# A change to a kernel

A Trainium2 kernel in raw Bass. Each change is traced through the code before it is run; then its result is given, and at the end why.

## The inputs

From the reference program:

~~~python
kernel_name = 'mk_macaron_d1_jaxref_r8_fdc081'
_drawn_inputs = setup_inputs
def setup_inputs(seed: int=0):
    np.random.seed(seed)
    _w = jnp.asarray
    def _L0_attn_setup():
        import jax, jax.numpy as jnp
        import numpy as np
        EMBED_DIM = 128
        NUM_HEADS = 16
        HEAD_DIM = EMBED_DIM // NUM_HEADS
        MASKED = True
        key = jax.random.key(seed)
        ks = jax.random.split(key, 9)
        B, S, E = (4, 256, EMBED_DIM)
        sc = 1.0 / np.sqrt(E)
        return {'x': jax.random.normal(ks[0], (B, S, E), jnp.float32), 'wq': jax.random.normal(ks[1], (E, E), jnp.float32) * sc, 'bq': jax.random.normal(ks[2], (E,), jnp.float32) * 0.02, 'wk': jax.random.normal(ks[3], (E, E), jnp.float32) * sc, 'bk': jax.random.normal(ks[4], (E,), jnp.float32) * 0.02, 'wv': jax.random.normal(ks[5], (E, E), jnp.float32) * sc, 'bv': jax.random.normal(ks[6], (E,), jnp.float32) * 0.02, 'wo': jax.random.normal(ks[7], (E, E), jnp.float32) * sc, 'bo': jax.random.normal(ks[8], (E,), jnp.float32) * 0.02}
    _L0_attn_in = _L0_attn_setup()
    def _L0_ffn_setup():
        import jax, jax.numpy as jnp
        import numpy as np
        N_EXP = 8
        TOP_K = 2
        CAPACITY_FACTOR = 1.25
        key = jax.random.key(seed)
        ks = jax.random.split(key, 5)
        B, T, D = (4, 128, 128)
        H = 4 * D
        E = N_EXP
        x = jax.random.normal(ks[0], (B, T, D), jnp.float32)
        gate_w = jax.random.normal(ks[1], (D, E), jnp.float32) * 0.02
        c_fc = jax.random.normal(ks[2], (E, D, H), jnp.float32) * 0.02
        fc_bias = jnp.zeros((E, 1, H), jnp.float32)
        c_proj = jax.random.normal(ks[3], (E, H, D), jnp.float32) * 0.02
        proj_bias = jnp.zeros((E, 1, D), jnp.float32)
        return dict(x=x, gate_w=gate_w, c_fc=c_fc, fc_bias=fc_bias, c_proj=c_proj, proj_bias=proj_bias)
    _L0_ffn_in = _L0_ffn_setup()
    _d = {'L0_attn_x': _L0_attn_in['x'], 'L0_attn_wq': _L0_attn_in['wq'], 'L0_attn_bq': _L0_attn_in['bq'], 'L0_attn_wk': _L0_attn_in['wk'], 'L0_attn_bk': _L0_attn_in['bk'], 'L0_attn_wv': _L0_attn_in['wv'], 'L0_attn_bv': _L0_attn_in['bv'], 'L0_attn_wo': _L0_attn_in['wo'], 'L0_attn_bo': _L0_attn_in['bo'], 'L0_ffn_gate_w': _L0_ffn_in['gate_w'], 'L0_ffn_c_fc': _L0_ffn_in['c_fc'], 'L0_ffn_fc_bias': _L0_ffn_in['fc_bias'], 'L0_ffn_c_proj': _L0_ffn_in['c_proj'], 'L0_ffn_proj_bias': _L0_ffn_in['proj_bias']}
    _x0 = _d['L0_attn_x']
    _d['L0_attn_x'] = jax.random.normal(jax.random.fold_in(jax.random.key(seed), 1), (4, 1024, 128), dtype=_x0.dtype)
    del _x0
    return _d
def setup_inputs(seed=0):
    import zlib
    import numpy as np
    out = dict(_drawn_inputs(seed))
    spreads = {'L0_ffn_fc_bias': (0.0, 0.452), 'L0_ffn_proj_bias': (0.0, 0.1)}
    factors = {'L0_attn_bq': 8.0, 'L0_attn_bk': 8.0, 'L0_attn_bo': 2.694}
    for name, (base, spread) in spreads.items():
        noise = np.random.default_rng([zlib.crc32(name.encode()), seed]).standard_normal(out[name].shape)
        drawn = base * np.exp(spread * noise) if base else spread * noise
        out[name] = jnp.asarray(drawn.astype(out[name].dtype))
    for name, factor in factors.items():
        out[name] = (out[name] * factor).astype(out[name].dtype)
    return out
~~~

## The kernel

This version passes the check below. Parts that the changes do not touch are left out, as marked.

~~~python
import concourse.bass as bass
from concourse import mybir
from contextlib import ExitStack
def macaron_block_kernel(nc, x, wq, bq, wk, bk, wv, bv, wo, bo, gate_w, c_fc, fc_bias, c_proj, proj_bias, out):
    f32, bf16, i32 = mybir.dt.float32, mybir.dt.bfloat16, mybir.dt.int32
    ALU, ACT, AX = mybir.AluOpType, mybir.ActivationFunctionType, mybir.AxisListType
    P = 128
    B, S, D = x.shape
    N = B * S
    E, _, F = c_fc.shape
    FB = F // P
    T = S // P
    NT = N // P
    NH, DH = 16, D // 16
    TOPK = 2
    CAP = int(1.25 * N * TOPK / E)
    CT = CAP // P
    EPS = 1e-5
    NEG = -3.0e38
    ROW = D + 4
    C_ID, C_P0, C_P1 = D, D + 1, D + 2
    SKIP = 1.0e6
    HS = 4
    NG = NH // HS
# ... lines 25 to 30 stand in the diff
    UNITS = [(1, k) for k in range(T)] + [(0, k) for k in range(T // 2)]
    NU = len(UNITS)
    UNITS_LAST = UNITS[T:] + UNITS[:T]
    def units_of(last):
        return UNITS_LAST if last else UNITS
    def second_from(last):
        return T // 2 if last else T
    def unit_queries(u, last=False):
        hf, kb = units_of(last)[u]
        q0 = max(hf * HALF, kb * P)
        return q0, (hf + 1) * HALF - q0
    MASKED = [u for u in range(NU) if UNITS[u][1] * P >= UNITS[u][0] * HALF]
    MASKED_LAST = [u for u in range(NU) if UNITS_LAST[u][1] * P >= UNITS_LAST[u][0] * HALF]
    def masked_of(last):
        return MASKED_LAST if last else MASKED
    HB = T // 2
    M_COLS = 10
    M_DIAG = 6
# ... lines 49 to 54 left out
        for _, segs, row, col in full:
            for pair in range(2):
                MUNITS.append((hf, pair, segs, row, col, False))
        for segs, row, col in ends:
# ... lines 59 to 77 left out
    SLOT = {use: i % 3 for i, use in enumerate(RING)}
# ... lines 79 to 113 left out
    PRO = ["x_t0", "q0", "k0", "v0", "x_t1", "q1", "k1", "v1", ("max1", 0)]
    FIRST_USES, MID_USES, LAST_USES = bank_uses(True, False), bank_uses(False, False), bank_uses(False, True)
# ... lines 116 to 123 left out
    q_stack = nc.dram_tensor("q_stack", [B * NH * KS, S], bf16, kind="Internal").ap()
    k_stack = nc.dram_tensor("k_stack", [B * NH * KS, S], bf16, kind="Internal").ap()
    max_rows = nc.dram_tensor("max_rows", [2 * 3 * HS, HALF], bf16, kind="Internal").ap()
    whole = ExitStack()
    with whole:
# ... lines 129 to 132 left out
        def sem(name):
            return whole.enter_context(nc.semaphore(name))
        sb = maker(whole)
        two_banks = [whole.enter_context(nc.psum_tensor(f"banks{i}", [P, 2, 512], f32)) for i in range(4)]
        bank = [two_banks[i // 2][:, i % 2, :] for i in range(8)]
        ident = sb("ident", [P, P])
        identb = sb("identb", [P, P], bf16)
        before = sb("before", [P, P], bf16)
# ... lines 141 to 146 left out
        tok_id = sb("tok_id", [P, T])
        slot_of = sb("slot_of", [P, CT])
        sign = sb("sign", [P, T, TOPK])
        slot0 = sb("slot0", [P, T, TOPK])
        taken = sb("taken", [P, TOPK, E])
        firsts = sb("firsts", [P, E])
        seconds = sb("seconds", [P, E])
        total = sb("total", [P, E])
        is_first = sb("is_first", [P, E, CT])
        is_used = sb("is_used", [P, E, CT])
        window = sb("window", [P, E], i32)
        y_row = sb("y_row", [P, NT + T, TOPK], i32)
        y_w = sb("y_w", [P, NT, TOPK])
        e_base = sb("e_base", [P, E])
        iota_i = sb("iota_i", [P, 64], i32)
        iota_w = sb("iota_w", [P, P + E * CT], i32)
        wqT, wkT, wvT, woT = (sb(n, [P, P]) for n in ("wqT", "wkT", "wvT", "woT"))
        bq_c, bk_c = sb("bq_c", [P, 1]), sb("bk_c", [P, 1])
# ... lines 165 to 170 stand in the diff
        stat = sb("stat", [P, T, 6])
        mv = sb("mv", [P, T, 2])
        var_e = sb("var_e", [P, T])
        rstd = sb("rstd", [P, T])
        neg_mean = sb("neg_mean", [P, T])
        shift = sb("shift", [P, T])
        xT = sb("xT", [P, S])
        lg = sb("lg", [P, T, E])
        lg2 = sb("lg2", [P, T, E])
        eq = sb("eq", [P, T, E])
        cand = sb("cand", [P, T, E])
        top = sb("top", [P, T, TOPK])
        chosen = sb("chosen", [P, T, TOPK])
        hot = sb("hot", [P, T, TOPK, E], bf16)
        gap = sb("gap", [P, T])
        eg = sb("eg", [P, T])
        es = sb("es", [P, T])
        ranks = sb("ranks", [P, T, TOPK, E])
# ... lines 189 to 192 left out
        scattered = [sem("scattered")]
        rows_free = sem("rows_free")
        r_stat, r_rstd, r_shift, r_rows, r_hot, r_exp, r_idx, r_chain = (
            sem(n) for n in ("r_stat", "r_rstd", "r_shift", "r_rows", "r_hot", "r_exp", "r_idx", "r_chain"))
        passed = sem("passed")
# ... lines 198 to 211 left out
        class Steps:
            def __init__(self, eng, s, base, total):
                self.eng, self.s, self.base, self.total, self.k = eng, s, base, total, 0
            def __call__(self, ins):
                ins.then_inc(self.s, 1)
                self.k += 1
                self.eng.wait_ge(self.s, self.base + self.k)
# ... lines 219 to 226 left out
        def router_moments(dve, base):
            wait_apart(dve, r_chain, base + 1)
# ... lines 229 to 231 left out
            dve.wait_ge(r_chain, base + 2)
# ... lines 233 to 260 left out
        def router_top2(dve, lb, base, evac, evac_n):
            step = Steps(dve, r_chain, base, ROUTER_STEPS - 2)
# ... lines 263 to 267 left out
            def one_hot(l, k):
                wide = top[:, :, k:k + 1].broadcast_to([P, T, E])
# ... lines 270 to 272 left out
                return nc.vector.tensor_tensor(hot[:, :, k, :], place[:], chosen[:, :, k:k + 1].broadcast_to([P, T, E]),
# ... lines 274 to 276 left out
        def router_second(step):
            def one_hot(l, k):
                wide = top[:, :, k:k + 1].broadcast_to([P, T, E])
# ... lines 280 to 282 left out
                return nc.vector.tensor_tensor(hot[:, :, k, :], place[:], chosen[:, :, k:k + 1].broadcast_to([P, T, E]),
                                               ALU.is_equal)
            step(nc.vector.scalar_tensor_tensor(lg2[:], hot[:, :, 0, :], NEG, lg[:], ALU.mult, ALU.add))
# ... lines 286 to 301 left out
        def router_rank(rb, evac, step):
            W = TOPK * E
            tk = taken[:].rearrange("p k e -> p (k e)")
            step(nc.vector.tensor_tensor(ranks[:].rearrange("p t k e -> p t (k e)"),
                                         rb[:, 0:T * W].rearrange("p (t w) -> p t w", w=W),
                                         tk[:, None, :].broadcast_to([P, T, W]), ALU.add))
# ... lines 308 to 313 left out
        def router_places(step):
            nc.vector.tensor_scalar(over[:], rank[:], float(CAP), SKIP, ALU.is_ge, ALU.mult)
# ... lines 316 to 333 left out
        def router_windows(dve, s, at):
# ... lines 335 to 339 left out
            nc.vector.tensor_tensor(is_first[:], slot_of[:, None, :].broadcast_to([P, E, CT]),
                                    firsts[:, :, None].broadcast_to([P, E, CT]), ALU.is_lt).then_inc(s, 1)
            dve.wait_ge(s, at + 2)
            nc.vector.tensor_tensor(is_used[:], slot_of[:, None, :].broadcast_to([P, E, CT]),
                                    total[:, :, None].broadcast_to([P, E, CT]), ALU.is_lt).then_inc(s, 1)
# ... lines 345 to 349 left out
        def experts(tag, dest):
            rows_ld = [sem(f"rows_ld{tag}{i}") for i in range(2)]
            w_ld = [sem(f"w_ld{tag}{i}") for i in range(2)]
            t_full, t_evac, h_full, h_done, y_full, y_done, y_ready, added, e_chain = (
                sem(f"{n}{tag}") for n in ("t_full", "t_evac", "h_full", "h_done", "y_full", "y_done", "y_ready",
                                           "added", "e_chain"))
            with ExitStack() as part:
# ... lines 357 to 372 left out
                def _(sp):
# ... lines 374 to 378 left out
                    def load_weights(e, q):
# ... lines 380 to 384 left out
                        sp.dma_start(bpj[q][:], proj_bias.rearrange("e o d -> (e o) d")[bass.ds(e, 1), :]
                                     .broadcast_to([P, D])).then_inc(w_ld[q], 16)
# ... lines 387 to 444 left out
                def _(act):
                    def gelus(h, q):
                        e = 2 * h + q
                        for cc, (t0, n) in enumerate(CHUNKS):
# ... lines 449 to 459 left out
                def _(dve):
# ... lines 461 to 484 left out
                    def weighted(e, q, cc):
# ... lines 486 to 490 left out
                        nc.vector.tensor_tensor(y, y_bank[par][:, 0:n * P].rearrange("p (t d) -> p t d", d=D),
                                                bpj[q][:, None, :].broadcast_to([P, n, D]), ALU.add).then_inc(y_done, 1)
                        dve.wait_ge(y_done, c + 1)
                        nc.vector.tensor_tensor(y, y, pw[:, t0:t0 + n, None].broadcast_to([P, n, D]),
# ... lines 495 to 514 left out
                def _(pool):
                    def send(h, q):
                        e = 2 * h + q
                        wait_apart(pool, added, e * CT * 16)
                        for cc, (t0, n) in enumerate(CHUNKS):
                            wait_apart(pool, y_ready, NC * e + cc + 1)
                            for t in range(t0, t0 + n):
                                nc.gpsimd.indirect_dma_start(
                                    dest, bass.IndirectOffsetOnAxis(ap=ids[q][:, t:t + 1], axis=0), ys[q][:, t, :],
                                    None, bounds_check=N - 1, oob_is_err=False, compute_op=ALU.add).then_inc(added, 16)
                    pairs(nc.gpsimd, E // 2, send)
                    wait_apart(pool, added, E * CT * 16)
        U = NT // 2
        SLOTS = E * CT
        W = TOPK * E
        s_w, s_gate, s_zero = (sem(n) for n in ("s_w", "s_gate", "s_zero"))
        s_iota, s_const, s_cdve, s_wt = (sem(n) for n in ("s_iota", "s_const", "s_cdve", "s_wt"))
        x_ld = [sem(f"x_ld{i}") for i in range(B)]
        (x_stat, x_mom, x_pow, x_rstd, xt_full, xt_evac, lg_full, lg_done, hot_ok, gap_ok, exp_ok, rk_full, place_ok,
         a_eq, a_num, b_hot, table_full, slot_ok, d_chain) = (
            sem(n) for n in ("x_stat", "x_mom", "x_pow", "x_rstd", "xt_full", "xt_evac", "lg_full", "lg_done", "hot_ok",
                             "gap_ok", "exp_ok", "rk_full", "place_ok", "a_eq", "a_num", "b_hot", "table_full", "slot_ok",
                             "d_chain"))
        got = [[sem(f"got{i}{g}") for g in range(NC)] for i in range(2)]
# ... lines 539 to 545 stand in the diff
            sb1 = maker(part)
            wraw = sb1("wraw", [P, 4, P])
            braw = sb1("braw", [E * FB, P])
            xin = [sb1(f"xin{i}", [P, T, D]) for i in range(B)]
            xrow = [sb1(f"xrow{i}", [P, T, D]) for i in range(B)]
            xT1 = [sb1(f"xT1{i}", [P, S]) for i in range(2)]
            st1 = sb1("st1", [P, NT, 6])
            mv1 = sb1("mv1", [P, NT, 2])
            var1, rs1, nm1, sh1 = (sb1(n, [P, NT]) for n in ("var1", "rs1", "nm1", "sh1"))
            place1 = sb1("place1", [P, U, E])
            lgs, lgs2, eqs, cands = (sb1(n, [P, U, E]) for n in ("lgs", "lgs2", "eqs", "cands"))
            top1, chosen1, rank1, pos1 = (sb1(n, [P, NT, TOPK]) for n in ("top1", "chosen1", "rank1", "pos1"))
            hot1 = sb1("hot1", [P, NT, TOPK, E], bf16)
            gap1, eg1, es1, pr1, p21, fsel = (sb1(n, [P, NT]) for n in ("gap1", "eg1", "es1", "pr1", "p21", "fsel"))
            rks = sb1("rks", [P, U, W])
            fs1 = sb1("fs1", [P, NT, E])
            taken1 = [sb1(f"taken1{i}", [P, W]) for i in range(3)]
            over1 = sb1("over1", [P, U, TOPK])
# ... lines 564 to 591 left out
            def _(sp):
# ... lines 593 to 595 left out
                def load_weights(e):
# ... lines 597 to 600 left out
                    sp.dma_start(b_dn[q][:], proj_bias[e].broadcast_to([P, D])).then_inc(w1_ld[q], 16)
# ... lines 602 to 608 left out
                for e in range(E):
# ... lines 610 to 613 left out
                    for cc, (t0, n) in enumerate(CHUNKS):
# ... lines 615 to 624 left out
            def _(pool):
                nc.gpsimd.iota(iota_i[:, 0:CT], pattern=[[P, CT]], base=0, channel_multiplier=1)
                nc.gpsimd.iota(iota_i[:, 32:32 + T], pattern=[[P, T]], base=0, channel_multiplier=1)
                nc.gpsimd.iota(iota_i[:, 48:48 + E], pattern=[[-1, E]], base=E, channel_multiplier=0)
                nc.gpsimd.iota(iota_w[:, 0:P], pattern=[[1, P]], base=0, channel_multiplier=0)
                nc.gpsimd.iota(iota_w[:, P:P + SLOTS], pattern=[[1, SLOTS]], base=-SLOTS, channel_multiplier=0
                               ).then_inc(s_iota, 1)
                wait_apart(pool, s_cdve, 1)
                for tile_ in (ident, identb):
                    nc.gpsimd.affine_select(out=tile_[:], in_=tile_[:], compare_op=ALU.not_equal, fill=1.0, base=0,
                                            pattern=[[-1, P]], channel_multiplier=1).then_inc(s_const, 1)
                nc.gpsimd.affine_select(out=before[:], in_=before[:], compare_op=ALU.is_gt, fill=0.0, base=0,
                                        pattern=[[1, P]], channel_multiplier=-1).then_inc(s_const, 1)
                for b in range(B):
                    ts = slice(b * T, b * T + T)
                    pool.wait_ge(x_mom, b + 1)
                    nc.gpsimd.tensor_tensor(rs1[:, ts], var1[:, ts], half_neg[:], ALU.pow).then_inc(x_pow, 1)
                    pool.wait_ge(x_pow, b + 1)
# ... lines 643 to 648 stand in the diff
                    q = e % 2
                    wait(pool, tr_full, NC * (e - 1))
                    if e > 0:
                        pool.wait_ge(up_full, FB * (NC * (e - 1) + (2 if e == 1 else 1)))
                    for g, (t0, n) in enumerate(CHUNKS):
                        for t in range(t0, t0 + n):
                            nc.gpsimd.indirect_dma_start(
                                xe[q][:, t, :], None, xn_rows[:, :],
                                bass.IndirectOffsetOnAxis(ap=slot_tok[:, e * CT + t:e * CT + t + 1], axis=0),
                                bounds_check=N - 1, oob_is_err=False).then_inc(got[q][g], 16)
                for q in range(2):
                    for g, (t0, n) in enumerate(CHUNKS):
                        pool.wait_ge(got[q][g], 16 * n * E // 2)
            @block.vector
            def _(dve):
# ... lines 664 to 669 stand in the diff
                nc.vector.memset(taken1[0][:], 0.0)
                nc.vector.memset(zero[:], 0.0).then_inc(s_zero, 1)
                dve.wait_ge(s_const, 1)
                nc.vector.tensor_scalar(centre[:], ident[:], -1.0 / D, None, ALU.add).then_inc(gate_ok, 1)
                def stats(b):
                    dve.wait_ge(x_ld[b], 16)
                    for t in range(T):
                        i = nc.vector.bn_stats(st1[:, b * T + t, :], xin[b][:, t, :])
                    i.then_inc(x_stat, 1)
                    dve.wait_ge(x_stat, 2 * b + 1)
                    for t in range(T):
                        i = nc.vector.bn_aggr(mv1[:, b * T + t, :], st1[:, b * T + t, :])
                    i.then_inc(x_stat, 1)
                    dve.wait_ge(x_stat, 2 * b + 2)
                    ts = slice(b * T, b * T + T)
                    nc.vector.tensor_scalar(nm1[:, ts], mv1[:, ts, 0], -1.0, None, ALU.mult)
                    nc.vector.tensor_scalar(var1[:, ts], mv1[:, ts, 1], EPS, None, ALU.add).then_inc(x_mom, 1)
                for b in range(2):
# ... lines 688 to 698 left out
                nc.vector.tensor_copy(place[:], iota_i[:, None, 48:48 + E].broadcast_to([P, T, E]))
                nc.vector.tensor_copy(place1[:], iota_i[:, None, 48:48 + E].broadcast_to([P, U, E]))
# ... lines 701 to 709 left out
                def choose(c):
                    ts = slice(c * U, c * U + U)
# ... lines 712 to 716 left out
                    def one_hot(l, k):
                        step(nc.vector.tensor_tensor(eqs[:], l[:], top1[:, ts, k:k + 1].broadcast_to([P, U, E]),
# ... lines 719 to 721 left out
                        return nc.vector.tensor_tensor(hot1[:, ts, k, :], place1[:], chosen1[:, ts, k:k + 1]
                                                       .broadcast_to([P, U, E]), ALU.is_equal)
                    step(one_hot(lgs, 0))
                    step(nc.vector.scalar_tensor_tensor(lgs2[:], hot1[:, ts, 0, :], NEG, lgs[:], ALU.mult, ALU.add))
# ... lines 726 to 728 left out
                def rank(c):
                    ts = slice(c * U, c * U + U)
                    dve.wait_ge(rk_full, c + 1)
                    nc.vector.tensor_tensor(taken1[c + 1][:], taken1[c][:], rk_bank[c][:, U * W:U * W + W], ALU.add)
                    step(nc.vector.tensor_tensor(rks[:], rk_bank[c][:, 0:U * W].rearrange("p (t w) -> p t w", w=W),
                                                 taken1[c][:, None, :].broadcast_to([P, U, W]), ALU.add))
# ... lines 735 to 737 left out
                    nc.vector.tensor_scalar(over1[:], rank1[:, ts, :], float(CAP), SKIP, ALU.is_ge, ALU.mult)
# ... lines 739 to 747 left out
                def one_hots(c):
                    nc.vector.tensor_tensor(a_one[c][:], iota_high[:, None, None, :].broadcast_to([P, U, TOPK, SLOTS]),
                                            high_b[:, :, :, None].broadcast_to([P, U, TOPK, SLOTS]),
# ... lines 751 to 769 left out
                for n, w in enumerate((wqT, wkT, wvT, woT)):
# ... lines 771 to 773 left out
                step(nc.vector.tensor_tensor(is_first[:], slot_of[:, None, :].broadcast_to([P, E, CT]),
                                             firsts[:, :, None].broadcast_to([P, E, CT]), ALU.is_lt))
                dve.wait_ge(table_full, 2)
                wide = is_first[:].rearrange("p e t -> p (e t)")[:, None, :].broadcast_to([P, 2, SLOTS])
# ... lines 778 to 784 left out
                step(nc.vector.tensor_tensor(fs1[:], hot1[:, :, 1, :], firsts[:, None, :].broadcast_to([P, NT, E]), ALU.mult))
                step(nc.vector.tensor_reduce(fsel[:], fs1[:], AX.X, ALU.add))
                step(nc.vector.tensor_tensor(fsel[:], pos1[:, :, 1], fsel[:], ALU.is_ge))
# ... lines 788 to 807 left out
                def biased(e, q, use, cc):
# ... lines 809 to 813 left out
                    nc.vector.tensor_tensor(ye[q][:, t0:t0 + n, :], y_bank[(cc + NC * q) % 2][:, 0:n * P]
                                            .rearrange("p (t d) -> p t d", d=D),
                                            b_dn[q][:, None, :].broadcast_to([P, n, D]), ALU.add).then_inc(dn_done, 1)
# ... lines 817 to 835 left out
            def _(act):
                act.dma_start(gate[:], gate_w).then_inc(s_gate, 16)
                for n, w in enumerate((wq, wk, wv, wo)):
# ... lines 839 to 842 left out
                act.dma_start(bv_r[:], bv.rearrange("(o n) -> o n", o=1).broadcast_to([P, D])).then_inc(s_w, 16)
                act.dma_start(bo_r[:], bo.rearrange("(o n) -> o n", o=1).broadcast_to([P, D])).then_inc(s_w, 16)
# ... lines 845 to 856 left out
                act.wait_ge(gate_mm, 1)
                nc.scalar.copy(gate_c[:], bank[6][:, 424:424 + E]).then_inc(gate_ok, 1)
# ... lines 859 to 874 left out
                def gelus(h, q):
                    e = 2 * h + q
                    for cc, (t0, n) in enumerate(CHUNKS):
# ... lines 878 to 888 left out
            def _(pe):
# ... lines 890 to 898 left out
                def logits1(b):
                    if b == 0:
                        pe.wait_ge(gate_ok, 2)
# ... lines 902 to 927 left out
                pe.wait_ge(gate_ok, 1)
                nc.tensor.matmul(bank[6][:, 424:424 + E], centre[:], gate[:], start=True, stop=True).then_inc(gate_mm, 1)
# ... lines 930 to 997 left out
        m_full, m_done, s_full, e_done, masked, pv_done, o_done, c_full, c_evac, parts_ok, v_copied = (
            sem(n) for n in ("m_full", "m_done", "s_full", "e_done", "masked", "pv_done", "o_done", "c_full", "c_evac",
                             "parts_ok", "v_copied"))
        qa_ld = [sem(f"qa_ld{i}") for i in range(2)]
        qb_ld = [sem(f"qb_ld{i}") for i in range(2)]
        kp_ld = [sem(f"kp_ld{i}") for i in range(NG)]
        max_ld = [[sem(f"max_ld{hf}{i}") for i in range(2)] for hf in range(2)]
        max_st, x1_ld, x2_ld, x2_st, x2_bias, stack_st = (
            sem(n) for n in ("max_st", "x1_ld", "x2_ld", "x2_st", "x2_bias", "stack_st"))
        n_stat, n_rstd, n_done, n_chain, part_one, rest_ok, split_ok, cleared, p_chain, v_ones, ctx_chain, win2 = (
            sem(n) for n in ("n_stat", "n_rstd", "n_done", "n_chain", "part_one", "rest_ok", "split_ok", "cleared",
                             "p_chain", "v_ones", "ctx_chain", "win2"))
        half_ok, r_num, n_pow = (sem(n) for n in ("half_ok", "r_num", "n_pow"))
        l_mom, l_var, l_rstd, l_rows, l_hot, l_exp, l_idx = (
            sem(n) for n in ("l_mom", "l_var", "l_rstd", "l_rows", "l_hot", "l_exp", "l_idx"))
        l_chain = [sem(f"l_chain{i}") for i in range(2)]
        f_chain, f_var, f_rstd, f_norm, stack0_st = (sem(n) for n in ("f_chain", "f_var", "f_rstd", "f_norm", "stack0_st"))
        y_got = [sem(f"y_got{i}") for i in range(2)]
        y_scaled, y_first, x1_ok, x1_st, y_ix = (sem(n) for n in ("y_scaled", "y_first", "x1_ok", "x1_st", "y_ix"))
        with ExitStack() as part:
            sba = maker(part)
            qa = [sba(f"qa{i}", [P, HS // 2, S], bf16) for i in range(2)]
            qb = [sba(f"qb{i}", [P, HS // 2, S], bf16) for i in range(2)]
            kp = [sba(f"kp{i}", [P, HS // 2, S], bf16) for i in range(NG)]
            pt = [sba(f"pt{i}", [P, HS, 512]) for i in range(PTS)]
            v_all = sba("v_all", [P, B * T, NH, DH + 1])
            vs = [sba(f"vs{i}", [P, T, HS, VW]) for i in range(2)]
# ... lines 1025 to 1041 left out
            m_blk = [sba(f"m_blk{i}", [P, HS, HB, M_COLS]) for i in range(2)]
            m_of = [sba(f"m_of{i}", [P, HS, T // 2]) for i in range(2)]
            m_neg = sba("m_neg", [P, HS, T // 2])
            m_parts = [sba(f"m_parts{i}", [P, 3, HS, T // 2], bf16) for i in range(2)]
            MR = 3 * HS * T // 2
            m_rows = [sba(f"m_rows{i}", [MR, P], bf16) for i in range(2)]
            recip = sba("recip", [P, T // 2, HS])
            block = part.enter_context(nc.Block())
            ring, o_bank, c_bank = two_banks[0:3], bank[6], bank[7]
            m_bank = c_bank.bitcast(bf16)
            PRO_BANK = {name: bank[i] for i, name in enumerate(PRO[:8])}
            class Batch:
                def __init__(self, b, kind):
# ... lines 1055 to 1057 left out
                    if self.first:
                        base = len(PRO)
                    else:
                        base = len(PRO) + len(FIRST_USES) + (b - 1) * len(MID_USES)
                    self.at = {name: base + i for i, name in enumerate(uses)}
            pro_at = {name: i for i, name in enumerate(PRO)}
            tail_at = {name: TAIL_AT + i for i, name in enumerate(TAIL)}
# ... lines 1065 to 1079 left out
            STORES = 2 * (KS // DH) * 16
            @block.sync
            def _(sp):
                def load_stack(dst, stack, b, g, done):
                    src = stack[bass.ds(b * NH * KS + g * HS * KS, HS * KS), :].rearrange("(i s r) n -> s r i n", s=2, r=KS)
                    for s in range(2):
                        sp.dma_start(dst(s), src[s]).then_inc(done, 16)
                def load_q(dst, b, g, done):
                    load_stack(lambda s: dst[64 * s:64 * s + KS], q_stack, b, g, done)
                def load_k(b, g):
                    load_stack(lambda s: kp[g][64 * s:64 * s + KS], k_stack, b, g, kp_ld[g])
                def step(bt, g):
# ... lines 1092 to 1104 left out
                    if more:
                        wait_apart(sp, s_full, NS * n)
                        nb, ng = (b, g + 1) if g < NG - 1 else (b + 1, 0)
                        load_q(qb[1 - p], nb, ng, qb_ld[1 - p])
# ... lines 1109 to 1115 left out
                    if not (bt.final and g >= 2):
# ... lines 1117 to 1119 left out
                        load_q(qa[p], nb, ng, qa_ld[p])
# ... lines 1121 to 1126 left out
                def move(use, hf, b, g, k):
# ... lines 1128 to 1133 left out
                    for s in range(2):
                        src = max_rows[hf * 3 * HS:(hf + 1) * 3 * HS, :].rearrange("(c i s) n -> s c i n", c=3, s=2)[s]
                        dst = qb[par][64 * s + KS:64 * s + KS + 3]
                        sp.dma_start(dst[:, :, hf * HALF:(hf + 1) * HALF], src).then_inc(max_ld[hf][par], 16)
                def store_stacks(b):
                    wait_apart(sp, split_ok, 4 * (b + 1))
                    for stack, tiles, order in ((q_stack, parts[0], Q_PART), (k_stack, parts[1], K_PART)):
                        for c, j in enumerate(order):
                            dst = stack[bass.ds(b * NH * KS, NH * KS), :].rearrange("(h c d) n -> c h d n", h=NH, d=DH)[c]
                            sp.dma_start(dst, tiles[j][:]).then_inc(stack_st, 16)
                def store_first_stacks(h0, h1, done):
                    for j in range(3):
                        for which, stack, order in ((0, q_stack, Q_PART), (1, k_stack, K_PART)):
                            sp.wait_ge((part_one, rest_ok, split_ok)[j], 3 + which)
                            for c in range(len(order)):
                                if order[c] == j:
                                    dst = stack[0:NH * KS, :].rearrange("(h c d) n -> c h d n", h=NH, d=DH)[c]
# ... lines 1151 to 1159 left out
                store_first_stacks(0, HS, stack0_st)
                sp.wait_ge(stack0_st, STORES)
                wait_apart(sp, cleared, 2)
                load_q(qa[0], 0, 0, qa_ld[0])
                load_k(0, 0)
                load_q(qb[0], 0, 0, qb_ld[0])
                store_first_stacks(HS, NH, stack_st)
                wait_apart(sp, stack_st, STORES)
                load_q(qa[1], 0, 1, qa_ld[1])
# ... lines 1169 to 1177 left out
            def _(pe):
# ... lines 1179 to 1184 left out
                    else:
                        wait(pe, m_done, NM * (n + 1 if same else n) + k + 1)
                def score(par, g, n, u, pair):
                    last = n == NG * B - 1
                    hf, kb = units_of(last)[u]
                    q0, w = unit_queries(u, last)
                    for s in range(2):
                        rows_s = slice(64 * s, 64 * s + 64)
                        i = nc.tensor.matmul(ring[SLOT["score", 2 * u + pair]][:, s, 0:w],
                                             kp[g][rows_s, pair, kb * P:(kb + 1) * P],
                                             qb[par][rows_s, pair, q0:q0 + w], start=True, stop=True)
                    i.then_inc(s_full, 1)
                def maxima(g, b, m, slot):
                    par = g % 2
                    hf, pair, segs, _, _, diag = munits_of(is_last(b, g))[m]
                    if m == 0:
                        pe.wait_ge(qa_ld[par], LOADS * uses_of(b, g))
                        pe.wait_ge(kp_ld[g], LOADS * (b + 1))
# ... lines 1203 to 1209 stand in the diff
                                                 start=not diag or j == 0, stop=not diag)
# ... lines 1211 to 1218 stand in the diff
                def values(par, n, u):
                    last = n == NG * B - 1
                    hf, kb = units_of(last)[u]
                    q0, w = unit_queries(u, last)
                    turn_at = second_from(last)
                    if u in (0, turn_at):
                        wait(pe, o_done, 2 * n + u // turn_at)
                        if u == 0:
                            pe.wait_ge(v_copied, n + 1)
                    if u in masked_of(last):
                        pe.wait_ge(masked, len(MASKED) * n + masked_of(last).index(u) + 1)
                    else:
                        pe.wait_ge(e_done, NS * n + 2 * u + 2)
                    q = q0 - hf * HALF
                    for h in range(HS):
                        i = nc.tensor.matmul(o_bank[VW * h:VW * h + VW, q:q + w],
                                             vs[par][:, kb, h, :], pt[u % PTS][:, h, 0:w],
                                             start=u in (0, turn_at), stop=u in (turn_at - 1, NU - 1))
# ... lines 1237 to 1239 left out
                def max_rows_of(use, n, turn_no):
# ... lines 1241 to 1243 left out
                    nc.tensor.transpose(m_bank[0:MR, 0:P], m_parts[hf][:].rearrange("p c h t -> p (c h t)"),
                                        identb[:]).then_inc(c_full, 1)
                def turn(use, src, half, to=c_bank):
                    if to is c_bank:
                        bank_free(use)
                    for t in range(4):
                        i = nc.tensor.transpose(to[:, t * P:(t + 1) * P], src(4 * half + t), ident[:])
# ... lines 1251 to 1254 left out
                def project(use, w, half, to, ready):
                    bank_free(ready)
                    nc.tensor.matmul(to, w[:], xnT[:, half * 512:half * 512 + 512], start=True,
                                     stop=True).then_inc(c_full, 1)
                def by_token(use, srcT, w, half, to, ready):
                    bank_free(ready)
                    for t in range(4):
                        c = (4 * half + t) * P
                        i = nc.tensor.matmul(to[:, t * P:(t + 1) * P], srcT[:, c:c + P], w[:], start=True, stop=True)
                    i.then_inc(c_full, 1)
                def norm_task(at, name, b):
                    to = bank_of(at, name)
                    if name == "x_t0" and to is not c_bank:
                        pe.wait_ge(f_norm, 1)
                    elif name == "x_t0" or (name == "x_t1" and to is not c_bank):
                        pe.wait_ge(n_done, b + 1)
                    ready = at[name] if to is c_bank else at["x_t" + name[-1]] + 1
                    if name in ("x_t0", "x_t1"):
                        turn(at[name], lambda t: xn[:, t, :], int(name[-1]), to)
                    elif name[0] in "qk":
                        project(at[name], wqT if name[0] == "q" else wkT, int(name[-1]), to, ready)
                    else:
                        by_token(at[name], xnT, wvT, int(name[-1]), to, ready)
                def out_task(at, name, call):
                    to = bank_of(at, name)
                    if name in ("o_t0", "o_t1"):
                        turn(at[name], lambda t: ctx[:, t, :], int(name[-1]), to)
                    elif name in ("o_p0", "o_p1"):
                        by_token(at[name], ctxT, woT, int(name[-1]), to, at[name])
                    elif name in ("r_t0", "r_t1"):
                        if to is c_bank or name == "r_t0":
                            bank_free(at[name])
                        router_transpose(pe, call, 0, int(name[-1]), to, c_full)
                    elif name == "r_lg":
                        bank_free(at[name])
                        router_logits(pe, to, c_full)
                    else:
                        bank_free(at[name])
                        router_ranks(pe, call, to, c_full)
# ... lines 1294 to 1384 left out
            def _(act):
# ... lines 1386 to 1410 left out
                def second_part(use, which, half, slot):
                    s = slice(half * 512, half * 512 + 512)
                    act.wait_ge(c_evac, use + 1)
                    nc.scalar.copy(parts[which][1][:, s], rest[:, slot, :]).then_inc(rest_ok, 1)
# ... lines 1415 to 1434 left out
                def step(bt, g):
# ... lines 1436 to 1438 left out
                    for u in range(NU):
                        q0, w = unit_queries(u, is_last(b, g))
                        for pair in range(2):
# ... lines 1442 to 1444 left out
                            nc.scalar.activation(pt[u % PTS][:, 2 * pair:2 * pair + 2, 0:w],
                                                 ring[SLOT["score", 2 * u + pair]][:, :, 0:w], ACT.Exp,
# ... lines 1447 to 1484 left out
                def late_exp(half):
                    hs = slice(half * HB, half * HB + HB)
# ... lines 1487 to 1495 left out
            def _(dve):
                def reduce(n, m, slot):
                    last = n == NG * B - 1
                    hf, pair, segs, row, col, diag = munits_of(last)[m]
                    blocks = sum(k for _, _, k in segs)
                    heads = m_blk[hf][:, 2 * pair:2 * pair + 2]
                    if diag:
# ... lines 1503 to 1506 left out
                    nc.vector.tensor_reduce(dst, ring[slot][:, :, 0:blocks * P].rearrange("p s (j k) -> p s j k", k=P),
# ... lines 1508 to 1512 left out
                def context(use, n, g, hf):
                    dve.wait_ge(c_full, use + 1)
                    v = c_bank.rearrange("p (t h w) -> p t h w", t=4, h=HS)
                    nc.vector.reciprocal(recip[:], v[:, :, :, DH]).then_inc(ctx_chain, 1)
                    dve.wait_ge(ctx_chain, 2 * n + (1 if hf != (n == NG * B - 1) else 2))
                    nc.vector.tensor_tensor(
                        ctx[:, 4 * hf:4 * hf + 4, g * HS * DH:(g + 1) * HS * DH].rearrange("p t (h d) -> p t h d", h=HS),
                        v[:, :, :, 0:DH], recip[:, :, :, None].broadcast_to([P, 4, HS, DH]), ALU.mult).then_inc(c_evac, 1)
# ... lines 1521 to 1549 left out
                def first_sums(half):
                    chain, var_ok = (f_chain, f_var) if half == 0 else (n_chain, n_stat)
                    ts = slice(half * HB, half * HB + HB)
# ... lines 1553 to 1571 left out
                def third_part(which, half):
                    s = slice(half * 512, half * 512 + 512)
# ... lines 1574 to 1576 left out
                def remainder(use, b, which, half, src):
                    turn, slot = (2 * half + which, which) if b == 0 else (2 * which + half, half)
# ... lines 1579 to 1581 left out
                    nc.vector.scalar_tensor_tensor(rest[:, slot, :], src, (bq_c, bk_c)[which][:],
                                                   parts[which][0][:, half * 512:half * 512 + 512],
                                                   ALU.add, ALU.subtract).then_inc(c_evac, 1)
                def norm_task(at, name, b):
# ... lines 1586 to 1588 left out
                    elif name[0] == "v":
                        dve.wait_ge(c_full, at[name] + 1)
                        nc.vector.tensor_tensor(
                            v_all[:, bass.ds(b * T + 4 * half, 4), :, 0:DH],
                            bank_of(at, name).rearrange("p (t h d) -> p t h d", t=4, d=DH),
                            bv_r[:].rearrange("p (h d) -> p h d", d=DH)[:, None, :, :].broadcast_to([P, 4, NH, DH]),
# ... lines 1595 to 1661 left out
                def late_moments(half, use):
                    ts = slice(half * HB, half * HB + HB)
# ... lines 1664 to 1675 left out
                def late_norm(half):
                    ts = slice(half * HB, half * HB + HB)
# ... lines 1678 to 1687 left out
                def late_top2(half, step):
                    hs = slice(half * HB, half * HB + HB)
# ... lines 1690 to 1694 left out
                    def one_hot(l, k):
                        step(nc.vector.tensor_tensor(eq[:, hs], l[:, hs], top[:, hs, k:k + 1].broadcast_to([P, HB, E]),
# ... lines 1697 to 1699 left out
                        return nc.vector.tensor_tensor(hot[:, hs, k, :], place[:, hs],
                                                       chosen[:, hs, k:k + 1].broadcast_to([P, HB, E]), ALU.is_equal)
                    step(one_hot(lg, 0))
                    step(nc.vector.scalar_tensor_tensor(lg2[:, hs], hot[:, hs, 0, :], NEG, lg[:, hs], ALU.mult, ALU.add))
# ... lines 1704 to 1706 left out
                def late_rank(half, step):
                    hs = slice(half * HB, half * HB + HB)
# ... lines 1709 to 1715 left out
                    step(nc.vector.tensor_tensor(ranks[:, hs].rearrange("p t k e -> p t (k e)"),
                                                 c_bank[:, 0:HB * W2].rearrange("p (t w) -> p t w", w=W2),
                                                 tk[:, None, :].broadcast_to([P, HB, W2]), ALU.add))
                    nc.vector.tensor_tensor(tk, tk, c_bank[:, HB * W2:HB * W2 + W2], ALU.add).then_inc(c_evac, 1)
                    step(nc.vector.tensor_tensor(ranks[:, hs], ranks[:, hs], hot[:, hs], ALU.mult))
                    step(nc.vector.tensor_reduce(rank[:, hs], ranks[:, hs], AX.X, ALU.add))
                    nc.vector.tensor_scalar(over[:, hs], rank[:, hs], float(CAP), SKIP, ALU.is_ge, ALU.mult)
                    step(nc.vector.tensor_tensor(place_in[:, hs], rank[:, hs], sign[:, hs], ALU.mult))
                    step(nc.vector.scalar_tensor_tensor(place_in[:, hs], chosen[:, hs], -4.0 * CAP, place_in[:, hs], ALU.mult,
                                                        ALU.add))
                    step(nc.vector.tensor_tensor(place_in[:, hs], place_in[:, hs], over[:, hs], ALU.add))
                    dve.wait_ge(l_exp, half + 1)
                    step(nc.vector.tensor_scalar(es[:, hs], eg[:, hs], 1.0, None, ALU.add))
                    step(nc.vector.reciprocal(gap[:, hs], es[:, hs]))
                    nc.vector.tensor_copy(dst[:, :, C_P0], gap[:, hs])
                    nc.vector.tensor_tensor(dst[:, :, C_P1], gap[:, hs], eg[:, hs], ALU.mult)
                    nc.vector.tensor_tensor(late_ix[half][:].rearrange("p k t -> p t k"), place_in[:, hs], slot0[:, hs],
# ... lines 1733 to 1745 stand in the diff
                nc.vector.memset(v_all[:, :, :, DH], 1.0).then_inc(v_ones, 1)
                first_x1(0)
                first_sums(0)
                first_norm(0)
                norm_task(pro_at, "q0", 0)
                norm_task(pro_at, "k0", 0)
                first_x1(1)
                first_sums(1)
                third_part(0, 0)
                third_part(1, 0)
                norm_task(pro_at, "v0", 0)
                first_norm(1)
                norm_task(pro_at, "q1", 0)
                norm_task(pro_at, "k1", 0)
                third_part(0, 1)
                third_part(1, 1)
                norm_task(pro_at, "v1", 0)
# ... lines 1763 to 1778 left out
            def _(pool):
                PART_STEPS = 4
                def split_max(n, turn_no, k, used):
# ... lines 1782 to 1785 left out
                    base, c = PART_STEPS * k, [0]
                    def step(i):
                        c[0] += 1
                        i.then_inc(p_chain, 1)
                        wait_apart(pool, p_chain, base + c[0])
# ... lines 1791 to 1796 left out
                def third_part(b, which, half):
                    k = 4 * b + 2 * which + half
                    s = slice(half * 512, half * 512 + 512)
# ... lines 1800 to 1802 left out
                def copy_v(b, g, n, ready):
# ... lines 1804 to 1806 left out
                    nc.gpsimd.tensor_copy(vs[g % 2][:, :, :, 0:DH + 1],
                                          v_all[:, bass.ds(b * T, T), g * HS:(g + 1) * HS, :]).then_inc(v_copied, 1)
                def mask(n, u):
                    wait_apart(pool, e_done, NS * n + 2 * u + 2)
                    v = pt[u % PTS][:, :, 0:P]
                    nc.gpsimd.affine_select(out=v, in_=v, compare_op=ALU.is_ge, fill=0.0, base=0,
                                            pattern=[[0, HS], [1, P]], channel_multiplier=-1).then_inc(masked, 1)
# ... lines 1814 to 1825 left out
                def scale(b, half):
                    wait_apart(pool, y_got[half], 16 * TOPK * HB * (b + 1))
                    v = gy[:, half * HB:half * HB + HB]
                    nc.gpsimd.tensor_tensor(v, v, y_w[:, bass.ds(b * T + half * HB, HB), :, None]
                                            .broadcast_to([P, HB, TOPK, D]), ALU.mult).then_inc(y_scaled, 1)
                def add_x1(b, half):
                    s = slice(half * HB, half * HB + HB)
# ... lines 1833 to 1838 left out
                def bias_x2(b):
                    wait_apart(pool, x2_ld, 16 * (b + 1))
                    nc.gpsimd.tensor_tensor(x2[:], x2[:], bo_r[:, None, :].broadcast_to([P, T, D]), ALU.add).then_inc(x2_bias, 1)
                def late_rstd(half):
                    hs = slice(half * HB, half * HB + HB)
# ... lines 1844 to 1900 left out
                def first_rstd(half):
                    ts = slice(half * HB, half * HB + HB)
# ... lines 1903 to 1926 left out
def kernel(**inputs):
# ... lines 1928 to 1937 left out
    for i, (shape, dtype) in enumerate(_OUTS):
# ... lines 1939 to 1944 left out
~~~

## The check

Each version is built for the chip and then run in the instruction-level simulator with its race detector on. The run must end, and the outputs must be finite and agree with the reference within bounds. A version can fail by a data race, a semaphore race, a deadlock, NaN or inf, wrong values, a read of memory that it has not written, or a refusal by the build. The simulator fills memory that was never written with NaN and refuses most reads of bytes that still belong to an earlier tile.

## Change 1, to the kernel above

~~~diff
--- before.py
+++ after.py
@@ -25,6 +25,7 @@
     Q_PART = [0, 0, 0, 1, 1, 2]
     K_PART = [0, 1, 2, 0, 1, 0]
     KS = len(Q_PART) * DH
+    EDGE, STEP = KS + 4, 32
     HALF = S // 2
     SCALE = float(DH) ** -0.5
     VW = 32
@@ -165,6 +166,7 @@
         bv_r, bo_r = sb("bv_r", [P, P]), sb("bo_r", [P, P])
         bias_up = sb("bias_up", [P, E * FB])
         causal = sb("causal", [P, HS, P], bf16)
+        q_edge, k_edge = (sb(n, [P, P], bf16) for n in ("q_edge", "k_edge"))
         rows = [sb("rows", [P, T, ROW])]
         rows_l = sb("rows_l", [P, HB, ROW])
         late_ix = [sb(f"late_ix{i}", [P, TOPK, HB], i32) for i in range(2)]
@@ -539,7 +541,7 @@
         w1_ld = [sem(f"w1_ld{i}") for i in range(2)]
         y_st = [sem(f"y_st{i}") for i in range(2)]
         bucket_zero, xn_st = sem("bucket_zero"), sem("xn_st")
-        gate_mm, gate_ok = sem("gate_mm"), sem("gate_ok")
+        gate_mm, gate_ok, s_edge = sem("gate_mm"), sem("gate_ok"), sem("s_edge")
         tr_full, tr_evac, up_full, up_done, dn_full, dn_done, bias_ok = (
             sem(n) for n in ("tr_full", "tr_evac", "up_full", "up_done", "dn_full", "dn_done", "bias_ok"))
         with ExitStack() as part:
@@ -643,6 +645,19 @@
                     nc.gpsimd.tensor_tensor(sh1[:, ts], nm1[:, ts], rs1[:, ts], ALU.mult).then_inc(x_rstd, 1)
                 nc.gpsimd.affine_select(out=causal[:], in_=causal[:], compare_op=ALU.is_ge, fill=NEG, base=0,
                                         pattern=[[0, HS], [-1, P]], channel_multiplier=1).then_inc(s_const, 1)
+                for k, s in enumerate((slice(0, 64), slice(64, 128))):
+                    nc.gpsimd.affine_select(out=q_edge[s], in_=q_edge[s], compare_op=ALU.is_ge, fill=NEG, base=STEP * EDGE,
+                                            pattern=[[1, P]], channel_multiplier=-STEP).then_inc(s_edge, 1)
+                    nc.gpsimd.affine_select(out=k_edge[s], in_=k_edge[s], compare_op=ALU.is_ge, fill=0.0, base=STEP * EDGE,
+                                            pattern=[[1, P]], channel_multiplier=-STEP).then_inc(s_edge, 1)
+                    pool.wait_ge(s_edge, 4 * k + 2)
+                    nc.gpsimd.affine_select(out=k_edge[s], in_=k_edge[s], compare_op=ALU.is_ge, fill=0.0,
+                                            base=STEP - 1 - STEP * EDGE, pattern=[[-1, P]],
+                                            channel_multiplier=STEP).then_inc(s_edge, 1)
+                    pool.wait_ge(s_edge, 4 * k + 3)
+                    nc.gpsimd.affine_select(out=k_edge[s], in_=k_edge[s], compare_op=ALU.is_ge, fill=1.0, base=-EDGE,
+                                            pattern=[[0, P]], channel_multiplier=1).then_inc(s_edge, 1)
+                    pool.wait_ge(s_edge, 4 * k + 4)
                 pool.wait_ge(slot_ok, 1)
                 pool.wait_ge(xn_st, 16 * B)
                 for e in range(E):
@@ -664,6 +679,8 @@
                 nc.vector.memset(ident[:], 0.0)
                 nc.vector.memset(identb[:], 0.0)
                 nc.vector.memset(before[:], 1.0)
+                nc.vector.memset(q_edge[:], 0.0)
+                nc.vector.memset(k_edge[:], 1.0)
                 nc.vector.memset(causal[:], 0.0).then_inc(s_cdve, 1)
                 nc.vector.memset(onesb[:], 1.0)
                 nc.vector.memset(half_neg[:], -0.5)
@@ -1203,7 +1220,7 @@
                     at = 0
                     for j, (qt, kb, blocks) in enumerate(segs):
                         for s in range(2):
-                            rows_s = slice(64 * s, 64 * s + 64)
+                            rows_s = slice(64 * s, 64 * s + (64 if diag else KS))
                             i = nc.tensor.matmul(ring[slot][:, s, at:at + blocks * P],
                                                  qa[par][rows_s, pair, qt * P:(qt + 1) * P],
                                                  kp[g][rows_s, pair, kb * P:(kb + blocks) * P],
@@ -1211,8 +1228,10 @@
                         at += blocks * P
                     if diag:
                         for s in range(2):
-                            i = nc.tensor.matmul(ring[slot][:, s, :], identb[:], causal[:].rearrange("p h k -> p (h k)"),
-                                                 start=False, stop=True)
+                            for j in range(0, P, STEP):
+                                to = ring[slot][:, s, :].rearrange("p (t k) -> p t k", k=P)[:, :, j:j + STEP]
+                                i = nc.tensor.matmul(to, identb[j:j + STEP, :], causal[j:j + STEP, :, j:j + STEP],
+                                                     start=False, stop=True)
                     i.then_inc(m_full, 1)
                 def uses_of(b, g):
                     return 2 * b + g // 2 + 1
@@ -1733,13 +1752,17 @@
                                             ALU.add).then_inc(l_idx, 1)
                 for t_ in m_blk:
                     nc.vector.memset(t_[:], NEG)
-                for t_ in qa + qb:
+                for t_ in qa:
+                    i = nc.vector.tensor_copy(t_[:].rearrange("p i (t q) -> p (i t) q", q=P),
+                                              q_edge[:, None, :].broadcast_to([P, HS // 2 * T, P]))
+                for t_ in qb:
                     i = nc.vector.memset(t_[:], 0.0)
                 i.then_inc(cleared, 1)
                 nc.vector.tensor_copy(tok_id[:], tok_id0[:])
                 nc.vector.memset(taken[:], 0.0)
                 for t_ in kp:
-                    i = nc.vector.memset(t_[:], 1.0)
+                    i = nc.vector.tensor_copy(t_[:].rearrange("p i (t k) -> p (i t) k", k=P),
+                                              k_edge[:, None, :].broadcast_to([P, HS // 2 * T, P]))
                 i.then_inc(cleared, 1)
                 for t_ in vs:
                     nc.vector.memset(t_[:], 0.0)
~~~

### Trace

1. Hunks in order.
- Constants: `EDGE, STEP = KS + 4, 32`. With DH = 8, KS = 48 and EDGE = 52.
- SBUF: two bf16 [128,128] tensors, `q_edge` and `k_edge`, in `whole`; 512 bytes per partition.
- Semaphore: `s_edge`.
- Pool, first block: eight `affine_select` on partition halves 0:64 and 64:128.
- DVE, first block: two memsets before the one that raises `s_cdve`.
- PE `maxima`: 48 contraction rows instead of 64 when not diag.
- PE `maxima`: one K=128 mask matmul per `s` becomes four K=32 matmuls into strided columns of `ring[slot][:, s, :]`.
- DVE, attention block: `qa` and `kp` filled by copies of the edges; `qb` still zeroed.

2. Names and space. One semaphore joins roughly 140 countable in the printed lists, against the 256 on the core, of which some are reserved. The 512 bytes are small and no total can be formed.

3. Are the selects started after the memsets? Both new memsets precede `memset(causal[:], 0.0).then_inc(s_cdve, 1)` on DVE, a strict FIFO queue, and Pool has `wait_apart(pool, s_cdve, 1)` before all selects. The new writes stand beside `before` and `ident`, covered by the same count.

4. `s_edge` counts. For k=0 the q and k selects give 2, wait 2; the next gives 3, wait 3; the next 4, wait 4. For k=1: 6, 7, 8, with waits 6, 7, 8. Every wait equals all increments issued so far, so no other increment can meet it early. Each in-place select of `k_edge[s]` follows a wait on its predecessor. `q_edge[s]` is touched once per half. Pool drains to 8 before going on.

5. Contents, with p counted inside the half. `q_edge`: 1664 + j - 32p >= 0 keeps 0. Row 51 and lower are 0; row 52 is 0; row 53 is NEG for j < 32; row 54 for j < 64; row 55 for j < 96; rows 56 to 63 are NEG throughout. `k_edge`: the first select zeroes j < 32(p-52); the second, 31 - 1664 + 32p - j >= 0, keeps j <= 32(p-52)+31; the third sets rows below 52 back to 1. Result: row 52+t is 1 on key block t, rows 56 to 63 are 0, and rows 0 to 51 are 1.

6. Does the second half count channels from its own start? The same bases are used for 64:128, so the result needs a relative channel. The Trainium skill does not say how `affine_select` numbers channels from a nonzero start. This stays a small residual doubt.

7. Mask algebra. For key block t, the edge rows add q_edge[52+t, q], which is NEG exactly when q < 32t. That covers every 32-block above the diagonal. The mask matmul for j adds identb[p,q]*causal[p,h,j+k] for p in j..j+31, thus only queries of that block, with NEG where key > query. No element receives NEG twice. Rows 56 to 63 give NEG*0 = 0, finite. NEG is representable in bf16. The mask values are sound.

8. Do the other users of these tiles see wrong rows? `score` contracts 64 rows of `kp` with `qb`. `qb` is 0 in rows 51 to 63, its rows 48 to 50 receive the maxima, and `kp` holds 1 there. The 0/1 edge rows meet zero. In a non-diag maximum only rows 64s..64s+47 are read, exactly those `load_stack` writes, so `q_edge` does not leak in. In a diag maximum rows 48 to 51 are 0*1.

9. The fills. `qa` is [128,2,1024]; its view is [128,16,128], and `HS // 2 * T` = 16. `kp` is alike. `cleared` still rises once on the last `qb` memset and once on the last `kp` copy. `wait_apart(sp, cleared, 2)` precedes the loads. `q_edge` comes from Pool in the earlier block, and the DVE side prints no `s_edge` wait. Pool itself waited to 8 inside that block, and the attention part is a new `nc.Block()` whose SBUF part scope also follows the old one. The order rests on the block boundary, as for `causal` and `ident`; lines between are omitted.

10. Shapes of the mask matmul. `to` is [128,4,32] with a column step of 128 between groups, 128 fp32 in one bank. `causal[j:j+32, :, j:j+32]` is [32,4,32]; `identb[j:j+32, :]` is [32,128]. Start partitions 0, 32, 64 and 96 are the legal row tiles. `start` was true at segment 0 and set bits for all 512 columns by segment 3, so `start=False` accumulates. Each column gets one `stop=True`.

11. Are those four matmuls ordered against one another? For s=0:
- j=0 uses array rows 0 to 31 and writes bank `ring[slot][:, 0]`, all four quadrants.
- j=32 uses rows 32 to 63 and writes the same bank and quadrants.
- j=64 and j=96 follow alike.

The TensorE page says matmuls on different row groups run concurrently, starts about 4 ns apart. The PSUM page says different row tiles may not access one bank at the same time, that software must synchronise them, and that such writes in one tiling mode raise PSUM_COLLISION from 4 fp32 columns per matmul. Here there are 128 columns each, and disjoint columns do not help because the conflict is per bank and quadrant. Between the four there is no wait; only `i.then_inc(m_full, 1)` follows the last of the eight.

12. Compare the old arrangement. The 64-row products at rows 0 and 64 go to `[:, s, ...]`, so each row tile has its own bank, and the old mask used all 128 rows. Going from s=0, j=96 to s=1, j=0 changes the bank, which is harmless. Inside each s, three adjacent pairs share a bank. A 64-row product of half 1 followed by mask j=0 of half 0 touches different banks. The suspicion of step 11 finds no closing line. It arises in the first diag unit.

13. Weighing. Values, fills, counts and shapes hold. The remaining doubts are relative channel numbering and the block boundary. A concrete fault is four row tiles writing one PSUM bank × quadrant with nothing between them, met on every diag maxima unit. This fault goes unreported as a row-tile conflict if the detector does not see row tiles. The forecast is a PSUM bank conflict between the K=32 mask matmuls.

Verdict before the run: it fails with a data race (chance of passing: 42 in 100).

### Result

The version failed with a data race.

~~~text
PsumBankConflict: PSUM bank conflict (core 0): PE WRITE(banks0) and the earlier PE WRITE(banks0) both use PSUM bank 0, partitions 0-31, and nothing orders them: the earlier instruction is PE instruction #751 and engine PE is only synchronized with PE instructions through #734. PSUM collision: two Tensor Engine matmuls from different row tiles (stationary operands at SBUF partitions 0 and 32, tiling mode 32x128) write the same PSUM bank quadrant (partitions 0-127 and 0-127) without ordering. The PE array runs different row tiles of one tiling mode concurrently; on trn2 this is NRT error 1004 (PSUM_COLLISION) at 4 or more fp32 columns per matmul and silently wrong sums at 1-2 columns.
Prior Instruction I-2656 :  PE Matmult out=[dt.float32@banks0_set:[[1024, 128], [128, 4], [1, 32]]] in=[dt.bfloat16@causal_set:[[512, 32], [128, 4], [1, 32]], dt.bfloat16@identb_set:[[128, 32], [1, 128]]] start_tensor_calc=False stop_tensor_calc=True tile_size=(32, 128) tile_position=(0, 0) 
Current Instruction I-2657 :  PE Matmult out=[dt.float32@banks0_set+32:[[1024, 128], [128, 4], [1, 32]]] in=[dt.bfloat16@causal_set+16416:[[512, 32], [128, 4], [1, 32]], dt.bfloat16@identb_set+4096:[[128, 32], [1, 128]]] start_tensor_calc=False stop_tensor_calc=True tile_size=(32, 128) tile_position=(32, 0) 
~~~

## Trying a fix

Step 11 found this fault. PE instruction #751 and its successor are the s=0 mask matmuls for j=0 and j=32: stationary `identb` at partitions 0 and 32, mode 32x128, both writing bank 0 across partitions 0-127. A repair needs one row tile per bank; K=128, M=32 column tiles supply it.

~~~diff
--- before.py
+++ after.py
@@ -1230,6 +1230,6 @@
                         for s in range(2):
                             for j in range(0, P, STEP):
-                                to = ring[slot][:, s, :].rearrange("p (t k) -> p t k", k=P)[:, :, j:j + STEP]
-                                i = nc.tensor.matmul(to, identb[j:j + STEP, :], causal[j:j + STEP, :, j:j + STEP],
+                                to = ring[slot][j:j + STEP, s, :].rearrange("p (t k) -> p t k", k=P)[:, :, j:j + STEP]
+                                i = nc.tensor.matmul(to, identb[:, j:j + STEP], causal[:, :, j:j + STEP],
                                                      start=False, stop=True)
                     i.then_inc(m_full, 1)
~~~

Each mask matmul now spans all array rows and writes only quadrant j of the bank, so no two row tiles meet there. The identity columns select the same 32 queries, so the mask values stay. Columns off the block diagonal get no `stop=True`; `values` already leaves such columns in `o_bank`, with the same 32-partition column tiles. No count changes. The relative channel numbering of the second-half selects remains the main risk, and a fault hidden later is possible. Chance of passing: 85 in 100.

The patched version passed the check.

The run confirms that the bank conflict between the row tiles is gone; the patched version was not run on a chip. The patch cures the fault, without a wait. It gives up the K=32 contraction and the row tiling. The try's "A repair needs one row tile per bank" is too strict: disjoint quadrants would do too. Its "quadrant j" means the 32 partitions from j on. The channel numbering of the second-half selects stays unproven.

## Why change 1 failed

The PSUM page of the Trainium skill gives the deciding rule: different row tiles of one tiling mode must not write one bank × quadrant unordered. In-order completion of the matmuls does not lift it.

Before the change, one K=128 mask matmul per `s` used all array rows, so it had no second row tile beside it. The 64-row products of the two `s` go to different banks.

A chip would be harmed: each matmul has 4·32 = 128 fp32 columns, and the page reports error 1004 from 4 columns up.

The trace in hindsight. The forecast was right, and by the true cause. Step 11 decided it; step 12 correctly separated the 64-row products.

Step 10 ("by segment 3") rests on left-out lines, since the diagonal unit's `segs` are not printed. Step 9's order through the block boundary rests partly on omitted lines as well.

The patched version keeps the edge selects and copies. That settles, for the simulator, step 9's doubt about order. For step 6's doubt about channel numbering from partition 64 it shows only that the checked outputs stayed within bounds: softmax weights do not depend on the maximum that is subtracted, so a pass alone does not prove the numbering. Step 13's doubt whether the detector sees row tiles is settled by the message.

To carry over. When one K=128 matmul is split into matmuls at SBUF partitions 0, 32, 64 and 96, check that no two of these row tiles write the same PSUM bank and 32-partition quadrant unordered. Disjoint columns are not enough.
